# Gated recurrent mixer with a routed top-2 mixture-of-experts layer

A Trainium2 kernel in raw Bass, and a series of changes to it. Each change is traced through the code, then its result is given.

The kernel runs five engine programs ordered by explicit semaphores. Norm steps load `x` in pairs of batches, normalise it into `xn` and compute router logits, while gpsimd streams expert weights through `stage` and the scalar and gpsimd engines split them into hi and lo halves in `gu_w` and `dn_w`. The vector engine's `route` turns the logits of each of two groups into `rows`, by which gpsimd scatters tokens into DRAM sorted by expert. The sync engine feeds quads of four 128-row tiles to the expert loop and stores the results, which gpsimd gathers back per batch for the final combination. The buffer `work` is shared in turn by `stage`, `gate`, `silu_h`, `x_quad` and `y_quad`, so counts such as `s_wlo` decide when it changes hands.

## The inputs

The reference program's inputs, by name, type and shape:

~~~text
L0_attn_x: float32 [16, 512, 128]
L0_attn_norm_gamma: float32 [128]
L0_attn_norm_beta: float32 [128]
L0_attn_in_w: float32 [128, 512]
L0_attn_in_b: float32 [512]
L0_attn_dw_w: float32 [256, 7]
L0_attn_dw_b: float32 [256]
L0_attn_log_decay: float32 [256]
L0_attn_mix_w: float32 [256, 256]
L0_attn_mix_b: float32 [256]
L0_attn_out_w: float32 [256, 128]
L0_attn_out_b: float32 [128]
L0_ffn_Wr: float32 [128, 8]
L0_ffn_Wg: float32 [8, 128, 512]
L0_ffn_Wu: float32 [8, 128, 512]
L0_ffn_Wd: float32 [8, 512, 128]
~~~

## The kernel

This version passes the check below. Parts that the changes do not touch are left out, as marked.

~~~python
import concourse.bass as bass
from concourse import mybir
from contextlib import ExitStack
def recurrent_moe_block(nc, x, gamma, beta, in_w, in_b, dw_w, dw_b, log_decay, mix_w, mix_b,
                        out_w, out_b, w_route, w_gate, w_up, w_down, out):
    F32, F32R, I32, U32 = mybir.dt.float32, mybir.dt.float32r, mybir.dt.int32, mybir.dt.uint32
    ALU, ACT, AX = mybir.AluOpType, mybir.ActivationFunctionType, mybir.AxisListType
    P = 128
    B, T, D = x.shape
    H = in_w.shape[1] // 2
    K = dw_w.shape[1]
    E, _, HID = w_gate.shape
    TOPK = 2
    PAD = K - 1
    CB = H // P
    HB = HID // P
    S = T // P
    NS = B * S
    GROUPS = 2
    BG, SG = B // GROUPS, NS // GROUPS
    QT = 4
    NT = -(-(SG * TOPK + E - 1) // 8) * 8
    NQ = NT // QT
    TILES = GROUPS * NT
    EPS = 1e-5
    DEPTH_SCALE = 1.0 / (12 ** 0.5)
    HEAD = 5
    RING = 4
    x_v = x.rearrange("b (j p) d -> b p j d", p=P)
    out_v = out.rearrange("b (j p) d -> b p j d", p=P)
    sorted_x = [nc.dram_tensor(f"sorted_x{g}", [NT * P, D], F32, kind="Internal").ap()
                for g in range(GROUPS)]
    sorted_y = [nc.dram_tensor(f"sorted_y{g}", [NT * P, D], F32, kind="Internal").ap()
                for g in range(GROUPS)]
    sx_v = [v.rearrange("(q p s) d -> q p (s d)", p=P, s=QT) for v in sorted_x]
    sy_v = [v.rearrange("(q p s) d -> q p (s d)", p=P, s=QT) for v in sorted_y]
    ctx = ExitStack()
    with ctx:
        def sb(name, shape, dt=F32):
            return ctx.enter_context(nc.sbuf_tensor(name, shape, dt))
        def sem(name):
            return ctx.enter_context(nc.semaphore(name))
        xn = sb("xn", [P, NS * D])
        gu_w = sb("gu_w", [P, E * 2 * 2 * HID], F32R)
        dn_w = sb("dn_w", [P, E * 2 * HB * D], F32R)
        inw = sb("inw", [P, 2, 2 * H], F32R)
        mixw = sb("mixw", [P, 2, CB, H], F32R)
        outw = sb("outw", [P, 2, CB, D], F32R)
# ... lines 49 to 51 left out
        logits = sb("logits", [P, NS * E])
        rows = sb("rows", [P, TOPK, NS], U32)
        rw = sb("rw", [P, TOPK, NS])
        tile_expert = sb("tile_expert", [P, TILES], I32)
        var_n = sb("var_n", [P, NS])
        params = sb("params", [P, 64])
# ... lines 58 to 65 left out
        outb_f = sb("outb_f", [1, D])
        work = sb("work", [P, 6 * HID])
        stage = work[:, :].rearrange("p (r n) -> p r n", r=2)
        silu_h = work[:, 0:2 * HID].rearrange("p (r n) -> p r n", r=2)
        x_quad = work[:, 2 * HID:4 * HID].rearrange("p (r n) -> p r n", r=2)
        y_quad = work[:, 4 * HID:6 * HID].rearrange("p (r n) -> p r n", r=2)
        gate = work[:, 0:2 * HID].rearrange("p (c t) -> p c t", c=CB)
# ... lines 73 to 88 left out
        def scratch(*shape):
            n = 1
            for s in shape:
                n *= s
            v = ga[:, at[0]:at[0] + n]
            at[0] += n
            assert at[0] <= RING * S * TOPK * D
            return v if len(shape) == 1 else v.rearrange("p (a b) -> p a b", a=shape[0])
# ... lines 97 to 112 left out
        banks = [ctx.enter_context(nc.psum_tensor(f"bank{k}", [P, 512], F32)) for k in range(8)]
# ... lines 114 to 190 left out
            def __init__(self, engine, counter):
                self.engine, self.counter, self.base, self.n = engine, counter, 0, 0
            def __call__(self, instruction, wait=True):
                self.n += 1
                instruction.then_inc(self.counter, 1)
                if wait:
                    self.engine.wait_ge(self.counter, self.base + self.n)
        XW = 2 * S
        NORM_STEPS = B // 2
        GW = SG * E
        def experts_schedule(first, step, last):
            for k in range(8):
                step(k, k, True)
            with first(1, TILES // 8 - 1) as it:
                for k in range(8):
                    step(it * 8 + k, k, False)
            for k in range(8):
                step(TILES - 8 + k, k, True)
            for k in range(last):
                step(TILES + k, k, True)
        @block.sync
        def _(sp):
            def load_x(step_, par):
                for h in range(2):
                    sp.dma_start(x_in[par].rearrange("p (h j d) -> p h j d", h=2, d=D)[:, h],
                                 x_v[bass.ds(2 * step_ + h, 1)].rearrange("a p j d -> (a p) j d")
                                 ).then_inc(s_x[par], 16)
            load_x(0, 0)
            for dst, src in ((route_w[:, :], w_route),
# ... lines 220 to 225 left out
                             (mixb_c, mix_b.rearrange("(c p) -> p c", p=P)),
                             (ld_c, log_decay.rearrange("(c p) -> p c", p=P)),
                             (outb_f[:, :], out_b.rearrange("(a d) -> a d", a=1))):
                with nc.allow_non_contiguous_dma(reason="a few small parameters"):
                    sp.dma_start(dst, src).then_inc(s_params, 16)
            sp.dma_start(inw_raw, in_w).then_inc(s_mixraw, 16)
            sp.dma_start(mixw_raw.rearrange("p (c n) -> p c n", c=CB),
                         mix_w.rearrange("(c p) n -> p c n", p=P)).then_inc(s_mixraw, 16)
            sp.dma_start(outw_raw.rearrange("p (c n) -> p c n", c=CB),
                         out_w.rearrange("(c p) n -> p c n", p=P)).then_inc(s_mixraw, 16)
            load_x(1, 1)
            sp.wait_ge(s_zero, 1)
            zeros = hhl[:, 0, 0, :].bitcast(F32)
            for g in range(GROUPS):
                sp.dma_start(sx_v[g].rearrange("q p n -> p q n"),
                             zeros.rearrange("p (a n) -> p a n", a=1).to_broadcast([P, NQ, HID])
                             ).then_inc(s_zeroed, 16)
            with sp.Fori(1, NORM_STEPS // 2) as it:
                for par in range(2):
                    transposed = sp.snap(4 * it + 2 * par - 2)
                    sp.wait_ge(s_xnc, 2 * it + par - 1)
                    sp.wait_ge(s_xt, transposed)
                    load_x(2 * it + par, par)
            def quad_in(g, q, slot, reuse):
                if reuse:
                    sp.wait_ge(s_fx, (g * NQ + q - 1) * QT)
                sp.dma_start(x_quad[:, slot, :],
                             sx_v[g][bass.ds(q, 1)].rearrange("a p n -> (a p) n")
                             ).then_inc(s_q[slot], 16)
            def quad_out(g, q, slot):
                sp.wait_ge(s_fye, (g * NQ + q + 1) * QT)
                sp.dma_start(sy_v[g][bass.ds(q, 1)].rearrange("a p n -> (a p) n"),
                             y_quad[:, slot, :]).then_inc(s_yst[slot], 16)
            sp.wait_ge(s_wlo, 2 * E)
            for g in range(GROUPS):
                sp.wait_ge(s_scb, (g + 1) * BG)
                for slot in range(2):
                    quad_in(g, slot, slot, g > 0)
                    if g:
                        quad_out(g - 1, NQ - 2 + slot, slot)
                with sp.Fori(1, NQ // 2) as it:
                    for slot in range(2):
                        quad_in(g, 2 * it + slot, slot, True)
                        quad_out(g, 2 * it + slot - 2, slot)
            for slot in range(2):
                quad_out(GROUPS - 1, NQ - 2 + slot, slot)
            def batch_in(b):
                sp.dma_start(x_back.rearrange("p (j d) -> p j d", d=D),
                             x_v[bass.ds(b, 1)].rearrange("a p j d -> (a p) j d")
                             ).then_inc(s_xb, 16)
            def batch_out(b):
                sp.wait_ge(s_fin, b + 1)
                sp.dma_start(out_v[bass.ds(b, 1)].rearrange("a p j d -> (a p) j d"),
                             x_back.rearrange("p (j d) -> p j d", d=D)).then_inc(s_out, 16)
            batch_in(0)
            with sp.Fori(1, B) as b:
                batch_out(b - 1)
                sp.wait_ge(s_out, 16 * b)
                batch_in(b)
            batch_out(B - 1)
            sp.wait_ge(s_out, 16 * B)
        @block.gpsimd
        def _(pool):
            nc.gpsimd.memset(hhl[:, 0, 0, :].bitcast(F32), 0.0
                             ).then_inc(s_zero, 1)
            nc.gpsimd.memset(ident[:, :], 0.0).then_inc(s_const, 1)
            nc.gpsimd.memset(tri_f, 1.0).then_inc(s_tri, 1)
            pool.wait_ge(s_const, 1)
            nc.gpsimd.affine_select(out=ident[:, :], in_=ident[:, :], compare_op=ALU.not_equal,
                                    fill=1.0, base=0, pattern=[[-1, P]], channel_multiplier=1
                                    ).then_inc(s_const, 1)
            pool.wait_ge(s_tri, 1)
            nc.gpsimd.affine_select(out=tri_f[:, 0:P], in_=tri_f[:, 0:P], compare_op=ALU.is_ge,
                                    fill=0.0, base=-1, pattern=[[1, P]], channel_multiplier=-1
                                    ).then_inc(s_tri, 1)
            def load_expert(e, par):
                pool.dma_start(stage[:, par, 0:HID],
                               w_gate[bass.ds(e, 1)].rearrange("a p n -> (a p) n")
                               ).then_inc(s_w[par], 16)
                pool.dma_start(stage[:, par, HID:2 * HID],
                               w_up[bass.ds(e, 1)].rearrange("a p n -> (a p) n")
                               ).then_inc(s_w[par], 16)
                pool.dma_start(stage[:, par, 2 * HID:3 * HID].rearrange("p (h c) -> p h c", c=D),
                               w_down[bass.ds(e, 1)].rearrange("a (h p) c -> (a p) h c", p=P)
                               ).then_inc(s_w[par], 16)
            def split_expert(e, par):
                pool.wait_ge(s_whi, 2 * (e + 1))
                hi = gu_w[:, bass.ds(e * 4 * HID, 2 * HID)].bitcast(F32)
                lo = gu_w[:, bass.ds(e * 4 * HID + 2 * HID, 2 * HID)]
                nc.gpsimd.tensor_tensor(out=lo, in0=stage[:, par, 0:2 * HID], in1=hi,
                                        op=ALU.subtract).then_inc(s_wlo, 1)
                hi = dn_w[:, bass.ds(e * 2 * HID, HID)].bitcast(F32)
                lo = dn_w[:, bass.ds(e * 2 * HID + HID, HID)]
                nc.gpsimd.tensor_tensor(out=lo, in0=stage[:, par, 2 * HID:3 * HID], in1=hi,
                                        op=ALU.subtract).then_inc(s_wlo, 1)
            load_expert(0, 0)
            load_expert(1, 1)
            with pool.Fori(0, E // 2 - 1) as it:
                for par in range(2):
                    split_expert(2 * it + par, par)
                    pool.wait_ge(s_wlo, 2 * (2 * it + par + 1))
                    load_expert(2 * it + par + 2, par)
            def scatter(g):
                pool.wait_ge(s_place, g + 1)
                pool.wait_ge(s_xnc, (g + 1) * NORM_STEPS // GROUPS)
                if g == 0:
                    pool.wait_ge(s_zeroed, 32)
                for b in range(g * BG, (g + 1) * BG):
                    for t in range(b * S, (b + 1) * S):
                        for k in range(TOPK):
                            pool.indirect_dma_start(
                                sorted_x[g], bass.IndirectOffsetOnAxis(ap=rows[:, k, t:t + 1], axis=0),
                                xn[:, t * D:(t + 1) * D], None).then_inc(s_sc[b % 2], 16)
                    if b > g * BG:
                        confirm(s_sc, s_scb, b - 1)
                confirm(s_sc, s_scb, (g + 1) * BG - 1)
            def confirm(landed, batches, b):
                pool.wait_ge(landed[b % 2], 16 * TOPK * S * (b // 2 + 1))
                pool.sem_inc(batches, 1)
            for par in range(2):
                split_expert(E - 2 + par, par)
            scatter(0)
            scatter(1)
            for b in range(B):
                if b % BG == 0:
                    for slot in range(2):
                        pool.wait_ge(s_yst[slot], 16 * (b // BG + 1) * NQ // 2)
                if b == 0:
                    pool.wait_ge(s_mw, 1)
                if b >= RING:
                    pool.wait_ge(s_fin, b - RING + 1)
                for j in range(S):
                    for k in range(TOPK):
                        t, slot = b * S + j, ((b % RING) * S + j) * TOPK + k
                        pool.indirect_dma_start(
                            ga[:, slot * D:(slot + 1) * D], None, sorted_y[b // BG],
                            bass.IndirectOffsetOnAxis(ap=rows[:, k, t:t + 1], axis=0)
                        ).then_inc(s_gt[b % 2], 16)
                if b >= 1:
                    confirm(s_gt, s_gtb, b - 1)
            confirm(s_gt, s_gtb, B - 1)
        @block.scalar
        def _(act):
            def norm_step(s, par, first, with_experts=False):
                act.wait_ge(s_var, s + 1)
                act.activation(std, var_eps, ACT.Sqrt).then_inc(s_std, 1)
                for n in range(2 if with_experts else 0):
                    act.wait_ge(s_w[n], 48 * (s + 1))
                    act.activation(gu_w[:, bass.ds((2 * s + n) * 4 * HID, 2 * HID)],
                                   stage[:, n, 0:2 * HID], ACT.Copy).then_inc(s_whi, 1)
                    act.activation(dn_w[:, bass.ds((2 * s + n) * 2 * HID, HID)],
                                   stage[:, n, 2 * HID:3 * HID], ACT.Copy).then_inc(s_whi, 1)
                act.wait_ge(s_xnr, s + 1)
                act.activation(xn[:, bass.ds(s * XW * D, XW * D)], x_in[par], ACT.Copy
                               ).then_inc(s_xnc, 1)
                for h in range(2):
                    act.wait_ge(s_xt, 2 * s + h + 1)
                    if not first:
                        act.wait_ge(s_lg, 2 * s + h - 1)
                    act.activation(xn_t[h], banks[h][:, :], ACT.Copy).then_inc(s_xte, 1)
                for h in range(2):
                    act.wait_ge(s_lg, 2 * s + h + 1)
                    act.activation(logits[:, bass.ds((2 * s + h) * S * E, S * E)],
                                   banks[2 + h][:, 0:S * E], ACT.Copy).then_inc(s_lge, 1)
            def route(g):
                act.wait_ge(s_gap, g + 1)
                for k, sign in enumerate((1.0, -1.0)):
                    act.activation(rw[:, k, g * SG:(g + 1) * SG], gap, ACT.Sigmoid, scale=sign
                                   ).then_inc(s_sig, 1)
                act.wait_ge(s_nv, g + 1)
                act.activation(max1, var_n[:, g * SG:(g + 1) * SG], ACT.Sqrt).then_inc(s_nsd, 1)
            norm_step(0, 0, True, True)
            norm_step(1, 1, False, True)
            with act.Fori(1, NORM_STEPS // 4) as it:
                for par in range(2):
                    norm_step(2 * it + par, par, False, True)
            assert NORM_STEPS // GROUPS * 2 == E
            route(0)
            with act.Fori(NORM_STEPS // 4, NORM_STEPS // 2) as it:
                for par in range(2):
                    norm_step(2 * it + par, par, False)
            route(1)
            act.wait_ge(s_params, 16 * 9)
            act.activation(decay_c, ld_c, ACT.Sigmoid).then_inc(s_dec, 1)
            def make_z(b, first):
                if first:
                    act.wait_ge(s_xnc, NORM_STEPS)
                    act.wait_ge(s_xt, 2 * NORM_STEPS)
                    act.wait_ge(s_mw, 1)
                else:
                    act.wait_ge(s_zt, b)
                for j in range(S):
                    last = act.activation(z[:, j * D:(j + 1) * D],
                                          xn[:, bass.ds((b * S + j) * D, D)], ACT.Copy,
                                          scale=var_n[:, bass.ds(b * S + j, 1)])
                last.then_inc(s_z, 1)
                act.wait_ge(s_zt, b + 1)
                if not first:
                    act.wait_ge(s_g, 2 * b)
                act.activation(zhl[:, 0, :], banks[0][:, :], ACT.Copy).then_inc(s_zh, 1)
            def v_out(b, c, first):
                act.wait_ge(s_v, 2 * b + c + 1)
                if not first:
                    act.wait_ge(s_yl, 2 * b + c - 1)
                act.activation(vpad[:, c, PAD:PAD + T], banks[1 + c][:, :], ACT.Identity,
                               bias=bias_c[:, CB + c:CB + c + 1]).then_inc(s_ve, 1)
            def tap_and_gate(b, first):
                for c in range(CB):
                    act.wait_ge(s_ve, 2 * b + c + 1)
                    if not first:
                        act.wait_ge(s_gvl, 2 * b + c - 1)
                    act.activation(acc[:, c * T:(c + 1) * T], vpad[:, c, 0:T], ACT.Identity,
                                   scale=dww_c[:, c * K:c * K + 1], bias=addb_c[:, c:c + 1]
                                   ).then_inc(s_t0, 1)
                if first:
                    act.wait_ge(s_wlo, 2 * E)
                for c in range(CB):
                    act.wait_ge(s_g, 2 * b + c + 1)
                    act.activation(gate[:, c, :], banks[3 + c][:, :], ACT.Sigmoid,
                                   bias=bias_c[:, c:c + 1]).then_inc(s_ge, 1)
            def mixer_a(b, first):
                make_z(b, first)
                for c in range(CB):
                    v_out(b, c, first)
                tap_and_gate(b, first)
            def mixer_b(b, more, with_final):
                if more:
                    make_z(b + 1, False)
                for c in range(CB):
                    act.wait_ge(s_y, 2 * b + c + 1)
                    if not (isinstance(b, int) and b == 0):
                        act.wait_ge(s_o, b)
                    act.activation(chl[:, 0, c, :], vpad[:, c, PAD:PAD + T], ACT.Copy
                                   ).then_inc(s_yh, 1)
                if more:
# ... lines 461 to 463 left out
                for c in range(CB):
                    act.wait_ge(s_gv, 2 * b + c + 1)
                    act.activation(chl[:, 0, c, :], acc[:, c * T:(c + 1) * T], ACT.Copy
                                   ).then_inc(s_gvh, 1)
                if with_final:
# ... lines 469 to 471 left out
            def final(b):
                act.wait_ge(s_fc, b + 1)
                v = ga[:, bass.ds((b % RING) * S * TOPK * D, S * TOPK * D)] \
                    .rearrange("p (j k d) -> p j k d", j=S, k=TOPK)[:, :, 0, :]
                act.activation(v, v, ACT.Silu).then_inc(s_fsi, 1)
# ... lines 477 to 481 left out
            def expert_step(i, k, ends):
# ... lines 483 to 497 left out
                if not ends or 0 <= old < TILES:
                    slot, sub = ((k - 2) // QT) % 2, (k - 2) % QT
                    act.wait_ge(s_fy, old + 1)
                    if sub == 0 and (not ends or old >= 2 * QT):
                        act.wait_ge(s_yst[slot], 16 * (old // (2 * QT)) if ends
                                    else 2 * (old - 4 * slot))
                    act.activation(y_quad[:, slot, sub * D:(sub + 1) * D], banks[7][:, 0:D],
                                   ACT.Copy).then_inc(s_fye, 1)
            def x_hi(i, par, ends):
                act.wait_ge(s_fx, i + 1)
                if not ends or i >= 2:
                    act.wait_ge(s_fu, i - 1)
                act.activation(xhl[:, par, 0, :], banks[0][:, 0:P], ACT.Copy).then_inc(s_fxh, 1)
            act.wait_ge(s_gv, 2 * HEAD)
            x_hi(0, 0, True)
            experts_schedule(act.Fori, expert_step, 2)
            act.wait_ge(s_ft, TILES)
            make_z(HEAD, False)
            for c in range(CB):
# ... lines 517 to 524 left out
        def _(dve):
            V = nc.vector
# ... lines 527 to 536 left out
            NORM_LINKS = 12
            def norm_step(s, par):
                norm.base, norm.n = s * NORM_LINKS, 0
                xs = x_in[par]
                dve.wait_ge(s_x[par], 32 * ((s - par) // 2 + 1) if isinstance(s, int)
                            else 16 * (s - par) + 32)
                for j in range(XW):
                    last = V.bn_stats(stats[:, j, :], xs[:, j * D:(j + 1) * D])
                norm(last)
                mean, var = meanvar[:, 0, :], meanvar[:, 1, :]
                V.tensor_tensor(out=mean, in0=stats[:, :, 1], in1=stats[:, :, 4], op=ALU.add)
                V.tensor_tensor(out=newton, in0=stats[:, :, 1], in1=stats[:, :, 4],
                                op=ALU.subtract)
                norm(V.tensor_tensor(out=var, in0=stats[:, :, 2], in1=stats[:, :, 5], op=ALU.add))
                V.tensor_scalar(out=mean, in0=mean, scalar1=0.5, scalar2=None, op0=ALU.mult)
                norm(V.tensor_tensor(out=newton, in0=newton, in1=newton, op=ALU.mult))
                norm(V.scalar_tensor_tensor(out=var, in0=newton, scalar=D / 4, in1=var,
                                            op0=ALU.mult, op1=ALU.add))
                norm(V.tensor_scalar(out=var, in0=var, scalar1=1.0 / D, scalar2=None,
                                     op0=ALU.mult))
                V.tensor_scalar(out=var_eps, in0=var, scalar1=EPS, scalar2=None,
                                op0=ALU.add).then_inc(s_var, 1)
                dve.wait_ge(s_std, s + 1)
                norm(V.reciprocal(rstd, std))
                norm(V.tensor_tensor(out=newton, in0=rstd, in1=rstd, op=ALU.mult))
                norm(V.tensor_tensor(out=newton, in0=newton, in1=var_eps, op=ALU.mult))
                norm(V.tensor_scalar(out=newton, in0=newton, scalar1=-0.5, scalar2=1.5,
                                     op0=ALU.mult, op1=ALU.add))
                norm(V.tensor_tensor(out=rstd, in0=rstd, in1=newton, op=ALU.mult))
                for j in range(XW):
                    last = V.tensor_scalar(out=xs[:, j * D:(j + 1) * D],
                                           in0=xs[:, j * D:(j + 1) * D],
                                           scalar1=mean[:, j:j + 1], scalar2=rstd[:, j:j + 1],
                                           op0=ALU.subtract, op1=ALU.mult)
                last.then_inc(s_xnr, 1)
                norm(V.tensor_tensor(out=newton, in0=rstd, in1=rstd, op=ALU.mult))
                norm(V.tensor_tensor(out=var_n[:, bass.ds(s * XW, XW)], in0=newton,
                                     in1=var, op=ALU.mult))
                assert norm.n == NORM_LINKS
            link = Linked(dve, s_r)
            def by_tile(a, n=E):
                return a.rearrange("p (t a) -> p t a", a=1).to_broadcast([P, SG, n])
            def pick(values, largest, marks):
                link(V.tensor_reduce(out=largest, in_=values, axis=AX.X, op=ALU.max))
                link(V.tensor_tensor(out=same, in0=values, in1=by_tile(largest), op=ALU.is_equal))
                link(V.tensor_tensor(out=same, in0=same,
                                     in1=ramp.rearrange("p (a e) -> p a e", a=1)
                                     .to_broadcast([P, SG, E]), op=ALU.mult))
                link(V.tensor_reduce(out=code_max, in_=same, axis=AX.X, op=ALU.max))
                link(V.tensor_tensor(out=marks, in0=same, in1=by_tile(code_max), op=ALU.is_equal))
            def route(g):
                lg = logits[:, g * GW:(g + 1) * GW].rearrange("p (t e) -> p t e", e=E)
                dve.wait_ge(s_lge, (g + 1) * BG)
                pick(lg, max1, first_e)
                link(V.scalar_tensor_tensor(out=rest, in0=first_e, scalar=-3e38, in1=lg,
                                            op0=ALU.mult, op1=ALU.add))
                pick(rest, max2, second_e)
                V.tensor_tensor(out=picked.rearrange("p (t e) -> p t e", e=E), in0=first_e,
                                in1=second_e, op=ALU.add).then_inc(s_pick, 1)
                V.tensor_tensor(out=gap, in0=max1, in1=max2, op=ALU.subtract).then_inc(s_gap, 1)
                link(V.tensor_scalar(out=var_n[:, g * SG:(g + 1) * SG],
                                     in0=var_n[:, g * SG:(g + 1) * SG], scalar1=EPS, scalar2=None,
                                     op0=ALU.add))
                dve.sem_inc(s_nv, 1)
                dve.wait_ge(s_cnt, g + 1)
                link(V.tensor_copy(per_tile, banks[4][:, 0:GW].rearrange("p (t e) -> p e t", e=E)))
                flat = [v.rearrange("p e t -> p (e t)") for v in (per_tile, running, before)]
                link(V.tensor_tensor_scan(out=flat[1], data0=ones_f.to_broadcast([P, GW]),
                                          data1=flat[0], initial=0.0, op0=ALU.mult, op1=ALU.add))
                link(V.tensor_tensor(out=flat[2], in0=flat[1], in1=flat[0], op=ALU.subtract))
                link(V.tensor_tensor(out=n_e, in0=running[:, :, SG - 1], in1=before[:, :, 0],
                                     op=ALU.subtract))
                link(V.tensor_scalar(out=ints[:, 0:E], in0=n_e, scalar1=float(P - 1), scalar2=None,
                                     op0=ALU.add))
                link(V.tensor_scalar(out=ints[:, 0:E], in0=ints[:, 0:E], scalar1=7, scalar2=None,
                                     op0=ALU.arith_shift_right))
                link(V.tensor_copy(tiles_e, ints[:, 0:E]))
                link(V.tensor_tensor_scan(out=ends_e, data0=ones_f.to_broadcast([P, E]),
                                          data1=tiles_e, initial=0.0, op0=ALU.mult, op1=ALU.add))
                link(V.tensor_tensor(out=base_e, in0=ends_e, in1=tiles_e, op=ALU.subtract))
                link(V.scalar_tensor_tensor(out=base_e, in0=base_e, scalar=float(P),
                                            in1=before[:, :, 0], op0=ALU.mult, op1=ALU.subtract))
                link(V.tensor_tensor(out=place, in0=before,
                                     in1=base_e.rearrange("p (e a) -> p e a", a=1)
                                     .to_broadcast([P, E, SG]), op=ALU.add))
                link(V.tensor_tensor(out=place, in0=place,
                                     in1=banks[5][:, 0:GW].rearrange("p (t e) -> p e t", e=E),
                                     op=ALU.add))
                for k, marks in enumerate((first_e, second_e)):
                    link(V.tensor_tensor(out=same, in0=marks,
                                         in1=place.rearrange("p e t -> p t e"), op=ALU.mult))
                    link(V.tensor_reduce(out=code_max, in_=same, axis=AX.X, op=ALU.add))
                    i0, i1, i2 = (ints[:, n * SG:(n + 1) * SG] for n in range(3))
                    link(V.tensor_copy(i0, code_max))
                    link(V.tensor_scalar(out=i1, in0=i0, scalar1=P - 1, scalar2=2,
                                         op0=ALU.bitwise_and, op1=ALU.logical_shift_left))
                    link(V.tensor_scalar(out=i2, in0=i0, scalar1=7, scalar2=QT - 1,
                                         op0=ALU.logical_shift_right, op1=ALU.bitwise_and))
                    link(V.tensor_scalar(out=i0, in0=i0, scalar1=9, scalar2=9,
                                         op0=ALU.logical_shift_right, op1=ALU.logical_shift_left))
                    link(V.tensor_tensor(out=i0, in0=i0, in1=i1, op=ALU.bitwise_or))
                    link(V.tensor_tensor(out=rows[:, k, g * SG:(g + 1) * SG], in0=i0.bitcast(U32),
                                         in1=i2.bitcast(U32), op=ALU.bitwise_or))
                dve.sem_inc(s_place, 1)
                link(V.tensor_tensor_scan(out=tile_no, data0=ones_f.to_broadcast([P, NT]),
                                          data1=ones_f.to_broadcast([P, NT]), initial=0.0,
                                          op0=ALU.mult, op1=ALU.add))
                link(V.tensor_tensor(out=past,
                                     in0=ends_e.rearrange("p (a e) -> p a e", a=1)
                                     .to_broadcast([P, NT, E]),
                                     in1=tile_no.rearrange("p (t a) -> p t a", a=1)
                                     .to_broadcast([P, NT, E]), op=ALU.is_lt))
                link(V.tensor_reduce(out=n_past, in_=past, axis=AX.X, op=ALU.add))
                link(V.tensor_scalar(out=tile_expert[:, g * NT:(g + 1) * NT], in0=n_past,
                                     scalar1=float(E - 1), scalar2=None, op0=ALU.min))
                dve.wait_ge(s_sig, 2 * (g + 1))
                both = rw[:, :, g * SG:(g + 1) * SG]
# ... lines 654 to 684 left out
            link(V.tensor_copy(outb[:, 2, :], ones_f[0:1, :].to_broadcast([1, D])))
            dve.wait_ge(s_lg, 2 * NORM_STEPS)
            link(V.memset(vpad[:, :, 0:PAD], 0.0))
            dve.sem_inc(s_mw, 1)
            steps = Linked(dve, s_c)
            MIXER_LINKS = CB * (K - 1) + 2 * CB
            def z_lo(b, first):
                dve.wait_ge(s_zh, b + 1)
                if not first:
                    dve.wait_ge(s_g, 2 * b)
                V.tensor_tensor(out=zhl[:, 1, :], in0=banks[0][:, :], in1=zhl[:, 0, :].bitcast(F32),
                                op=ALU.subtract).then_inc(s_zl, 1)
            def conv(b, c):
                dve.wait_ge(s_t0, 2 * b + c + 1)
                a = acc[:, c * T:(c + 1) * T]
                for k in range(1, K):
                    steps(V.scalar_tensor_tensor(out=a, in0=vpad[:, c, k:k + T],
                                                 scalar=dww_c[:, c * K + k:c * K + k + 1], in1=a,
                                                 op0=ALU.mult, op1=ALU.add))
            def scan(b, c):
                v = vpad[:, c, PAD:PAD + T]
                V.tensor_tensor_scan(out=v, data0=decay_c[:, c:c + 1].to_broadcast([P, T]),
                                     data1=v, initial=0.0, op0=ALU.mult, op1=ALU.add
                                     ).then_inc(s_y, 1)
            def split(b, c, src, ready, done):
                dve.wait_ge(ready, 2 * b + c + 1)
                V.tensor_tensor(out=chl[:, 1, c, :], in0=src, in1=chl[:, 0, c, :].bitcast(F32),
                                op=ALU.subtract).then_inc(done, 1)
            def s_out(b):
                dve.wait_ge(s_o, b + 1)
                dve.wait_ge(s_scb, b + 1)
                v = xn[:, bass.ds(b * S * D, S * D)]
                V.tensor_tensor(out=v, in0=v, in1=banks[7][:, :], op=ALU.add).then_inc(s_s, 1)
            def mixer_b(b, more, with_final):
                steps.base, steps.n = b * MIXER_LINKS, 0
# ... lines 720 to 758 left out
            def finish(b):
                combine_steps.base, combine_steps.n = b * 2 + 1, 0
                dve.wait_ge(s_fsi, b + 1)
                dve.wait_ge(s_s, b + 1)
                v = ga[:, bass.ds((b % RING) * S * TOPK * D, S * TOPK * D)] \
                    .rearrange("p (j k d) -> p j k d", j=S, k=TOPK)[:, :, 0, :]
                s_b = xn[:, bass.ds(b * S * D, S * D)].rearrange("p (j d) -> p j d", d=D)
                combine_steps(V.tensor_tensor(out=v, in0=v, in1=s_b, op=ALU.mult))
                dve.wait_ge(s_xb, 16 * (b + 1))
                xb = x_back.rearrange("p (j d) -> p j d", d=D)
                V.tensor_tensor(out=xb, in0=xb, in1=v, op=ALU.add).then_inc(s_fin, 1)
            dve.wait_ge(s_dec, 1)
            z_lo(0, True)
# ... lines 772 to 775 left out
            def x_lo(i, par):
                dve.wait_ge(s_fxh, i + 1)
                V.tensor_tensor(out=xhl[:, par, 1, :], in0=banks[0][:, 0:P],
                                in1=xhl[:, par, 0, :].bitcast(F32), op=ALU.subtract
                                ).then_inc(s_fxl, 1)
# ... lines 781 to 805 left out
        def _(pe):
            mm = nc.tensor.matmul
            def three(out_ps, stat, mov, start, stop):
                mm(out_ps, stat[0], mov[0], start=start, stop=False)
                mm(out_ps, stat[0], mov[1], start=False, stop=False)
                return mm(out_ps, stat[1], mov[0], start=False, stop=stop)
            def norm_step(s, par, first):
                pe.wait_ge(s_xnr, s + 1)
                for h in range(2):
                    if not first:
                        pe.wait_ge(s_xte, 2 * s + h - 1)
                    for j in range(S):
                        t = h * S + j
                        last = nc.tensor.transpose(banks[h][:, j * P:(j + 1) * P],
                                                   x_in[par][:, t * D:(t + 1) * D], ident[:, :])
                    last.then_inc(s_xt, 1)
                for h in range(2):
                    pe.wait_ge(s_xte, 2 * s + h + 1)
                    if not first:
                        pe.wait_ge(s_lge, 2 * s + h - 1)
                    for j in range(S):
                        last = mm(banks[2 + h][:, j * E:(j + 1) * E], xn_t[h][:, j * P:(j + 1) * P],
                                  route_w[:, :], start=True, stop=True)
                    last.then_inc(s_lg, 1)
            def count(g):
                pe.wait_ge(s_pick, g + 1)
                if g:
                    pe.wait_ge(s_place, g)
                mm(banks[4][:, 0:GW], ones_r, picked, start=True, stop=True)
                mm(banks[5][:, 0:GW], tri, picked, start=True, stop=True).then_inc(s_cnt, 1)
# ... lines 836 to 852 left out
            last.then_inc(s_bmm, 1)
            def z_turn(b, first):
                pe.wait_ge(s_z, b + 1)
                if first:
                    pe.wait_ge(s_mw, 1)
                else:
                    pe.wait_ge(s_zl, b)
                for j in range(S):
                    last = nc.tensor.transpose(banks[0][:, j * P:(j + 1) * P],
                                               z[:, j * D:(j + 1) * D], ident[:, :])
                last.then_inc(s_zt, 1)
            def project(b, first):
                pe.wait_ge(s_zl, b + 1)
                for kind, done, emptied, bank in ((1, s_v, s_ve, 1), (0, s_g, s_ge, 3)):
                    for c in range(CB):
                        if not first:
                            pe.wait_ge(emptied, 2 * b + c - 1)
                        n = (kind * CB + c) * P
                        three(banks[bank + c][:, :], [inw[:, l, n:n + P] for l in range(2)],
                              [zhl[:, l, :] for l in range(2)], True, True).then_inc(done, 1)
# ... lines 873 to 900 left out
            def x_turn(i, k, ends):
                slot, sub = (k // QT) % 2, k % QT
                if sub == 0:
                    pe.wait_ge(s_q[slot], 16 * (i // (2 * QT) + 1) if ends
                               else 2 * (i - 4 * slot) + 16)
                if not ends or i >= 1:
                    pe.wait_ge(s_fxl, i)
                nc.tensor.transpose(banks[0][:, 0:P], x_quad[:, slot, sub * P:(sub + 1) * P],
                                    ident[:, :]).then_inc(s_fx, 1)
            def expert_step(i, k, ends):
                if k == 0:
# ... lines 912 to 936 left out
                if not ends or 0 <= i - 2 < TILES:
# ... lines 938 to 940 left out
                    if not ends or i - 2 >= 1:
                        pe.wait_ge(s_fye, i - 2)
                    for n in range(HB):
                        last = three(banks[7][:, 0:D],
# ... lines 945 to 948 left out
            experts = {}
            pe.wait_ge(s_wlo, 2 * E)
            pe.wait_ge(s_s, HEAD)
            x_turn(0, 0, True)
            experts_schedule(pe.Fori, expert_step, 2)
            pe.wait_ge(s_fye, TILES)
            z_turn(HEAD, False)
            project(HEAD, False)
# ... lines 957 to 959 left out
_INS = ['L0_attn_x', 'L0_attn_norm_gamma', 'L0_attn_norm_beta', 'L0_attn_in_w', 'L0_attn_in_b',
        'L0_attn_dw_w', 'L0_attn_dw_b', 'L0_attn_log_decay', 'L0_attn_mix_w', 'L0_attn_mix_b',
        'L0_attn_out_w', 'L0_attn_out_b', 'L0_ffn_Wr', 'L0_ffn_Wg', 'L0_ffn_Wu', 'L0_ffn_Wd']
def kernel(**inputs):
# ... lines 964 to 969 left out
    for name in _INS:
        a = _np.ascontiguousarray(inputs[name])
        arrays[f"in_{name}_dram"] = a
        args.append(nc.dram_tensor(f"in_{name}_dram", a.shape, _mybir.dt.from_np(a.dtype),
                                   kind="ExternalInput").ap())
    shape = arrays["in_L0_attn_x_dram"].shape
    args.append(nc.dram_tensor("out_dram", shape, _mybir.dt.float32, kind="ExternalOutput").ap())
# ... lines 977 to 980 left out
~~~

## The check

Each version is built for the chip and then run in the instruction-level simulator with its race detector on. The run must end, and the outputs must be finite and agree with the reference within bounds. A version can fail by a data race (a PSUM bank conflict among them), a semaphore race, a deadlock, NaN or inf, wrong values, a read of memory that it has not written, or a refusal by the build. The simulator fills memory that was never written with NaN and refuses most reads of bytes that still belong to an earlier tile.

## Change 1, to the kernel above

~~~diff
--- before.py
+++ after.py
@@ -28,12 +28,10 @@
     RING = 4
     x_v = x.rearrange("b (j p) d -> b p j d", p=P)
     out_v = out.rearrange("b (j p) d -> b p j d", p=P)
-    sorted_x = [nc.dram_tensor(f"sorted_x{g}", [NT * P, D], F32, kind="Internal").ap()
-                for g in range(GROUPS)]
-    sorted_y = [nc.dram_tensor(f"sorted_y{g}", [NT * P, D], F32, kind="Internal").ap()
-                for g in range(GROUPS)]
-    sx_v = [v.rearrange("(q p s) d -> q p (s d)", p=P, s=QT) for v in sorted_x]
-    sy_v = [v.rearrange("(q p s) d -> q p (s d)", p=P, s=QT) for v in sorted_y]
+    sorted_x = nc.dram_tensor("sorted_x", [TILES * P, D], F32, kind="Internal").ap()
+    sorted_y = nc.dram_tensor("sorted_y", [TILES * P, D], F32, kind="Internal").ap()
+    sx_v = sorted_x.rearrange("(q p s) d -> q p (s d)", p=P, s=QT)
+    sy_v = sorted_y.rearrange("(q p s) d -> q p (s d)", p=P, s=QT)
     ctx = ExitStack()
     with ctx:
         def sb(name, shape, dt=F32):
@@ -236,39 +234,41 @@
             load_x(1, 1)
             sp.wait_ge(s_zero, 1)
             zeros = hhl[:, 0, 0, :].bitcast(F32)
-            for g in range(GROUPS):
-                sp.dma_start(sx_v[g].rearrange("q p n -> p q n"),
-                             zeros.rearrange("p (a n) -> p a n", a=1).to_broadcast([P, NQ, HID])
-                             ).then_inc(s_zeroed, 16)
+            for half in range(2):
+                sp.dma_start(sx_v[half * GROUPS * NQ // 2:(half + 1) * GROUPS * NQ // 2]
+                             .rearrange("q p n -> p q n"),
+                             zeros.rearrange("p (a n) -> p a n", a=1)
+                             .to_broadcast([P, GROUPS * NQ // 2, HID])).then_inc(s_zeroed, 16)
             with sp.Fori(1, NORM_STEPS // 2) as it:
                 for par in range(2):
                     transposed = sp.snap(4 * it + 2 * par - 2)
                     sp.wait_ge(s_xnc, 2 * it + par - 1)
                     sp.wait_ge(s_xt, transposed)
                     load_x(2 * it + par, par)
-            def quad_in(g, q, slot, reuse):
+            def quad_in(q, slot, reuse):
                 if reuse:
-                    sp.wait_ge(s_fx, (g * NQ + q - 1) * QT)
-                sp.dma_start(x_quad[:, slot, :],
-                             sx_v[g][bass.ds(q, 1)].rearrange("a p n -> (a p) n")
+                    sp.wait_ge(s_fx, (q - 1) * QT)
+                sp.dma_start(x_quad[:, slot, :], sx_v[bass.ds(q, 1)].rearrange("a p n -> (a p) n")
                              ).then_inc(s_q[slot], 16)
-            def quad_out(g, q, slot):
-                sp.wait_ge(s_fye, (g * NQ + q + 1) * QT)
-                sp.dma_start(sy_v[g][bass.ds(q, 1)].rearrange("a p n -> (a p) n"),
-                             y_quad[:, slot, :]).then_inc(s_yst[slot], 16)
+            def quad_out(q, slot):
+                sp.wait_ge(s_fye, (q + 1) * QT)
+                sp.dma_start(sy_v[bass.ds(q, 1)].rearrange("a p n -> (a p) n"), y_quad[:, slot, :]
+                             ).then_inc(s_yst[slot], 16)
             sp.wait_ge(s_wlo, 2 * E)
-            for g in range(GROUPS):
-                sp.wait_ge(s_scb, (g + 1) * BG)
+            sp.wait_ge(s_scb, BG)
+            quad_in(0, 0, False)
+            quad_in(1, 1, False)
+            with sp.Fori(1, NQ // 2) as it:
                 for slot in range(2):
-                    quad_in(g, slot, slot, g > 0)
-                    if g:
-                        quad_out(g - 1, NQ - 2 + slot, slot)
-                with sp.Fori(1, NQ // 2) as it:
-                    for slot in range(2):
-                        quad_in(g, 2 * it + slot, slot, True)
-                        quad_out(g, 2 * it + slot - 2, slot)
+                    quad_in(2 * it + slot, slot, True)
+                    quad_out(2 * it + slot - 2, slot)
+            sp.wait_ge(s_scb, 2 * BG)
+            with sp.Fori(NQ // 2, NQ) as it:
+                for slot in range(2):
+                    quad_in(2 * it + slot, slot, True)
+                    quad_out(2 * it + slot - 2, slot)
             for slot in range(2):
-                quad_out(GROUPS - 1, NQ - 2 + slot, slot)
+                quad_out(GROUPS * NQ - 2 + slot, slot)
             def batch_in(b):
                 sp.dma_start(x_back.rearrange("p (j d) -> p j d", d=D),
                              x_v[bass.ds(b, 1)].rearrange("a p j d -> (a p) j d")
@@ -334,7 +334,7 @@
                     for t in range(b * S, (b + 1) * S):
                         for k in range(TOPK):
                             pool.indirect_dma_start(
-                                sorted_x[g], bass.IndirectOffsetOnAxis(ap=rows[:, k, t:t + 1], axis=0),
+                                sorted_x, bass.IndirectOffsetOnAxis(ap=rows[:, k, t:t + 1], axis=0),
                                 xn[:, t * D:(t + 1) * D], None).then_inc(s_sc[b % 2], 16)
                     if b > g * BG:
                         confirm(s_sc, s_scb, b - 1)
@@ -342,9 +342,9 @@
             def confirm(landed, batches, b):
                 pool.wait_ge(landed[b % 2], 16 * TOPK * S * (b // 2 + 1))
                 pool.sem_inc(batches, 1)
+            scatter(0)
             for par in range(2):
                 split_expert(E - 2 + par, par)
-            scatter(0)
             scatter(1)
             for b in range(B):
                 if b % BG == 0:
@@ -358,7 +358,7 @@
                     for k in range(TOPK):
                         t, slot = b * S + j, ((b % RING) * S + j) * TOPK + k
                         pool.indirect_dma_start(
-                            ga[:, slot * D:(slot + 1) * D], None, sorted_y[b // BG],
+                            ga[:, slot * D:(slot + 1) * D], None, sorted_y,
                             bass.IndirectOffsetOnAxis(ap=rows[:, k, t:t + 1], axis=0)
                         ).then_inc(s_gt[b % 2], 16)
                 if b >= 1:
@@ -616,6 +616,8 @@
                 link(V.tensor_tensor(out=base_e, in0=ends_e, in1=tiles_e, op=ALU.subtract))
                 link(V.scalar_tensor_tensor(out=base_e, in0=base_e, scalar=float(P),
                                             in1=before[:, :, 0], op0=ALU.mult, op1=ALU.subtract))
+                link(V.tensor_scalar(out=base_e, in0=base_e, scalar1=float(g * NT * P),
+                                     scalar2=None, op0=ALU.add))
                 link(V.tensor_tensor(out=place, in0=before,
                                      in1=base_e.rearrange("p (e a) -> p e a", a=1)
                                      .to_broadcast([P, E, SG]), op=ALU.add))
~~~

The per-group DRAM buffers become one sorted_x and one sorted_y, base_e gains a g * NT * P offset, the sync loops run over all quads, and scatter(0) precedes the last two split_expert calls. Two things are to be checked: whether indirect DMAs on sorted_x and sorted_y stay ordered or disjoint against quad_in and quad_out, and whether scatter(0)'s waits can be met before those split_expert calls.

Quad q of `sx_v` and `sy_v` is rows 512q to 512q+511. The `rows` steps keep bits 9 and up of a place, and `NT` is a multiple of 8, so `float(g * NT * P)` moves group 1 by whole quads, into NQ to 2NQ-1. Quads below NQ are read after `sp.wait_ge(s_scb, BG)`, the others after `sp.wait_ge(s_scb, 2 * BG)`. `confirm` raises `s_scb` only when a batch's scatters have landed. Gathers with b below BG wait for NQ/2 stores on each `s_yst[slot]`, all of group 0, while later stores fill other quads. Every pair is ordered or disjoint.

`scatter(0)` waits for `s_place`, for `s_xnc` at half of NORM_STEPS and for `s_zeroed` at 32. The loop above it has issued the last `load_expert`, so the `s_w` waits of those norm steps are met. The vector engine's `route` raises `s_place` after `s_lge` and `s_cnt`. The zeroing DMAs, 16 counts each, precede `sp.wait_ge(s_wlo, 2 * E)`. All three waits are met without the last two splits.

Verdict: it passes the check.

Result: the version passed the check.

## Change 2, on top of change 1

~~~diff
--- before.py
+++ after.py
@@ -233,7 +233,7 @@
                          out_w.rearrange("(c p) n -> p c n", p=P)).then_inc(s_mixraw, 16)
             load_x(1, 1)
             sp.wait_ge(s_zero, 1)
-            zeros = hhl[:, 0, 0, :].bitcast(F32)
+            zeros = dn_w[:, (E - 1) * 2 * HID:(E - 1) * 2 * HID + HID].bitcast(F32)
             for half in range(2):
                 sp.dma_start(sx_v[half * GROUPS * NQ // 2:(half + 1) * GROUPS * NQ // 2]
                              .rearrange("q p n -> p q n"),
@@ -241,9 +241,8 @@
                              .to_broadcast([P, GROUPS * NQ // 2, HID])).then_inc(s_zeroed, 16)
             with sp.Fori(1, NORM_STEPS // 2) as it:
                 for par in range(2):
-                    transposed = sp.snap(4 * it + 2 * par - 2)
                     sp.wait_ge(s_xnc, 2 * it + par - 1)
-                    sp.wait_ge(s_xt, transposed)
+                    sp.wait_ge(s_xt, 2 * (2 * it + par - 1))
                     load_x(2 * it + par, par)
             def quad_in(q, slot, reuse):
                 if reuse:
@@ -286,7 +285,7 @@
             sp.wait_ge(s_out, 16 * B)
         @block.gpsimd
         def _(pool):
-            nc.gpsimd.memset(hhl[:, 0, 0, :].bitcast(F32), 0.0
+            nc.gpsimd.memset(dn_w[:, (E - 1) * 2 * HID:(E - 1) * 2 * HID + HID].bitcast(F32), 0.0
                              ).then_inc(s_zero, 1)
             nc.gpsimd.memset(ident[:, :], 0.0).then_inc(s_const, 1)
             nc.gpsimd.memset(tri_f, 1.0).then_inc(s_tri, 1)
@@ -366,15 +365,15 @@
             confirm(s_gt, s_gtb, B - 1)
         @block.scalar
         def _(act):
-            def norm_step(s, par, first, with_experts=False):
+            def norm_step(s, par, first):
                 act.wait_ge(s_var, s + 1)
                 act.activation(std, var_eps, ACT.Sqrt).then_inc(s_std, 1)
-                for n in range(2 if with_experts else 0):
-                    act.wait_ge(s_w[n], 48 * (s + 1))
-                    act.activation(gu_w[:, bass.ds((2 * s + n) * 4 * HID, 2 * HID)],
-                                   stage[:, n, 0:2 * HID], ACT.Copy).then_inc(s_whi, 1)
-                    act.activation(dn_w[:, bass.ds((2 * s + n) * 2 * HID, HID)],
-                                   stage[:, n, 2 * HID:3 * HID], ACT.Copy).then_inc(s_whi, 1)
+                act.wait_ge(s_w[par], 48 * ((s - par) // 2 + 1) if isinstance(s, int)
+                            else 24 * (s - par) + 48)
+                act.activation(gu_w[:, bass.ds(s * 4 * HID, 2 * HID)], stage[:, par, 0:2 * HID],
+                               ACT.Copy).then_inc(s_whi, 1)
+                act.activation(dn_w[:, bass.ds(s * 2 * HID, HID)], stage[:, par, 2 * HID:3 * HID],
+                               ACT.Copy).then_inc(s_whi, 1)
                 act.wait_ge(s_xnr, s + 1)
                 act.activation(xn[:, bass.ds(s * XW * D, XW * D)], x_in[par], ACT.Copy
                                ).then_inc(s_xnc, 1)
@@ -394,13 +393,13 @@
                                    ).then_inc(s_sig, 1)
                 act.wait_ge(s_nv, g + 1)
                 act.activation(max1, var_n[:, g * SG:(g + 1) * SG], ACT.Sqrt).then_inc(s_nsd, 1)
-            norm_step(0, 0, True, True)
-            norm_step(1, 1, False, True)
+            norm_step(0, 0, True)
+            norm_step(1, 1, False)
             with act.Fori(1, NORM_STEPS // 4) as it:
                 for par in range(2):
-                    norm_step(2 * it + par, par, False, True)
-            assert NORM_STEPS // GROUPS * 2 == E
+                    norm_step(2 * it + par, par, False)
             route(0)
+            act.wait_ge(s_zeroed, 32)
             with act.Fori(NORM_STEPS // 4, NORM_STEPS // 2) as it:
                 for par in range(2):
                     norm_step(2 * it + par, par, False)
@@ -437,8 +436,6 @@
                     act.activation(acc[:, c * T:(c + 1) * T], vpad[:, c, 0:T], ACT.Identity,
                                    scale=dww_c[:, c * K:c * K + 1], bias=addb_c[:, c:c + 1]
                                    ).then_inc(s_t0, 1)
-                if first:
-                    act.wait_ge(s_wlo, 2 * E)
                 for c in range(CB):
                     act.wait_ge(s_g, 2 * b + c + 1)
                     act.activation(gate[:, c, :], banks[3 + c][:, :], ACT.Sigmoid,
~~~

The zero source and its memset move to dn_w, norm_step copies one expert per step, a wait on s_zeroed is added, and the snap and tap_and_gate's s_wlo wait go. Two things are to be checked: whether every split_expert read of stage is ordered before gate is written over work, and whether the zeroing DMAs have read the dn_w slice before norm_step overwrites it.

`stage` row 0 is the first 3 * HID columns of `work`, and `gate` is `work[:, 0:2 * HID]`, on top of `stage[:, 0, 0:2 * HID]`. `split_expert(E - 2, 0)` reads those columns, behind `scatter(0)` in the gpsimd program. It waits for `s_whi` at 2 * (E - 1), raised in norm step E-2. The gate activations now wait for `s_g`: `project` raises it after `s_zl`, `z_lo` raises that after `s_zh`, and `make_z(0, True)` begins from `s_xnc`, `s_xt` and `s_mw`. This chain carries no count of `s_wlo`.

The scalar engine can thus finish its norm steps and write `gate` while gpsimd still waits in `scatter(0)` for its BG * S * TOPK scatters. The split can then read sigmoid values as weights, as its `s_whi` wait reaches no further than the hi copies of norm step E-2.

At the second place, the memset raises `s_zero`, two DMAs give 32 counts, and `act.wait_ge(s_zeroed, 32)` stands before step E-1, so the slice is safe. The inline `s_xt` threshold equals 4 * it + 2 * par - 2. The read of `work` remains unordered against the gate write.

Verdict: it fails with a data race.

Result: the version failed with a data race.

~~~text
RaceCondition: Single-core race (core 0)
READ(work) without proper synchronization with prior op WRITE(work) which is Activation instruction #81, but this READ is only synchronized with Activation instructions through #54.
Prior Instruction I-1461 : ACT Activation wait:S[g_product]>=1 out=[dt.float32@work_set:[[3072, 128], [1, 512]]] in=[dt.float32@bank3_set:[[512, 128], [1, 512]], dt.float32@params_set+6:[[64, 128], [1, 1]], 1, 0] func=ActivationFunctionType.Sigmoid  update:S[gate_ready]++1
Current Instruction I-564 :  PL TensorTensor wait:S[expert_hi]>=14 out=[dt.float32r@gu_w_set+13312:[[16384, 128], [1, 1024]]] in=[dt.float32@work_set:[[3072, 128], [1, 1024]], dt.float32@gu_w_set+12288:[[16384, 128], [1, 1024]]] op=AluOpType.subtract  update:S[expert_lo]++1
~~~

## Change 3, on top of change 1

~~~diff
--- before.py
+++ after.py
@@ -233,7 +233,7 @@
                          out_w.rearrange("(c p) n -> p c n", p=P)).then_inc(s_mixraw, 16)
             load_x(1, 1)
             sp.wait_ge(s_zero, 1)
-            zeros = hhl[:, 0, 0, :].bitcast(F32)
+            zeros = dn_w[:, (E - 1) * 2 * HID:(E - 1) * 2 * HID + HID].bitcast(F32)
             for half in range(2):
                 sp.dma_start(sx_v[half * GROUPS * NQ // 2:(half + 1) * GROUPS * NQ // 2]
                              .rearrange("q p n -> p q n"),
@@ -286,7 +286,7 @@
             sp.wait_ge(s_out, 16 * B)
         @block.gpsimd
         def _(pool):
-            nc.gpsimd.memset(hhl[:, 0, 0, :].bitcast(F32), 0.0
+            nc.gpsimd.memset(dn_w[:, (E - 1) * 2 * HID:(E - 1) * 2 * HID + HID].bitcast(F32), 0.0
                              ).then_inc(s_zero, 1)
             nc.gpsimd.memset(ident[:, :], 0.0).then_inc(s_const, 1)
             nc.gpsimd.memset(tri_f, 1.0).then_inc(s_tri, 1)
@@ -366,15 +366,15 @@
             confirm(s_gt, s_gtb, B - 1)
         @block.scalar
         def _(act):
-            def norm_step(s, par, first, with_experts=False):
+            def norm_step(s, par, first):
                 act.wait_ge(s_var, s + 1)
                 act.activation(std, var_eps, ACT.Sqrt).then_inc(s_std, 1)
-                for n in range(2 if with_experts else 0):
-                    act.wait_ge(s_w[n], 48 * (s + 1))
-                    act.activation(gu_w[:, bass.ds((2 * s + n) * 4 * HID, 2 * HID)],
-                                   stage[:, n, 0:2 * HID], ACT.Copy).then_inc(s_whi, 1)
-                    act.activation(dn_w[:, bass.ds((2 * s + n) * 2 * HID, HID)],
-                                   stage[:, n, 2 * HID:3 * HID], ACT.Copy).then_inc(s_whi, 1)
+                act.wait_ge(s_w[par], 48 * ((s - par) // 2 + 1) if isinstance(s, int)
+                            else 24 * (s - par) + 48)
+                act.activation(gu_w[:, bass.ds(s * 4 * HID, 2 * HID)], stage[:, par, 0:2 * HID],
+                               ACT.Copy).then_inc(s_whi, 1)
+                act.activation(dn_w[:, bass.ds(s * 2 * HID, HID)], stage[:, par, 2 * HID:3 * HID],
+                               ACT.Copy).then_inc(s_whi, 1)
                 act.wait_ge(s_xnr, s + 1)
                 act.activation(xn[:, bass.ds(s * XW * D, XW * D)], x_in[par], ACT.Copy
                                ).then_inc(s_xnc, 1)
@@ -394,13 +394,13 @@
                                    ).then_inc(s_sig, 1)
                 act.wait_ge(s_nv, g + 1)
                 act.activation(max1, var_n[:, g * SG:(g + 1) * SG], ACT.Sqrt).then_inc(s_nsd, 1)
-            norm_step(0, 0, True, True)
-            norm_step(1, 1, False, True)
+            norm_step(0, 0, True)
+            norm_step(1, 1, False)
             with act.Fori(1, NORM_STEPS // 4) as it:
                 for par in range(2):
-                    norm_step(2 * it + par, par, False, True)
-            assert NORM_STEPS // GROUPS * 2 == E
+                    norm_step(2 * it + par, par, False)
             route(0)
+            act.wait_ge(s_zeroed, 32)
             with act.Fori(NORM_STEPS // 4, NORM_STEPS // 2) as it:
                 for par in range(2):
                     norm_step(2 * it + par, par, False)
~~~

The zero source and its memset move to the last expert's dn_w slice, and the scalar engine's norm_step copies one expert in every step, with a wait on s_zeroed after route(0). Two things are to be checked: whether the zeroing DMAs finish reading that slice before norm_step writes it, and whether the s_w[par] thresholds match the loads of expert s and can always be reached.

The memset of the last expert's hi slice is first in the gpsimd program and raises `s_zero`. The sync engine waits for it, then issues two DMAs of 16 counts each on `s_zeroed`. `norm_step` now writes `dn_w` at `s * 2 * HID`. The version it starts from asserts `NORM_STEPS // GROUPS * 2 == E`, so the steps before `route(0)` touch experts 0 to E//2-1. Step E-1 lies behind `act.wait_ge(s_zeroed, 32)`, the full count, so both reads of the slice are over.

Each `load_expert` adds 3 * 16 = 48 to `s_w[par]`, and expert s is load (s - par) // 2 + 1 of its parity. `24 * (s - par) + 48` is the same number. For s of 2 and more, gpsimd issues load s after splitting expert s-2, which needs `s_whi` at 2 * (s - 1), raised by norm step s-2 at two copies a step. For its weights, step s needs no later step. The last load precedes `scatter(0)`, so both final steps get their weights, and `act.wait_ge(s_wlo, 2 * E)` still guards `gate`.

Verdict: it passes the check.

Result: the version passed the check.

## Change 4, on top of change 1

~~~diff
--- before.py
+++ after.py
@@ -241,9 +241,8 @@
                              .to_broadcast([P, GROUPS * NQ // 2, HID])).then_inc(s_zeroed, 16)
             with sp.Fori(1, NORM_STEPS // 2) as it:
                 for par in range(2):
-                    transposed = sp.snap(4 * it + 2 * par - 2)
                     sp.wait_ge(s_xnc, 2 * it + par - 1)
-                    sp.wait_ge(s_xt, transposed)
+                    sp.wait_ge(s_xt, 2 * (2 * it + par - 1))
                     load_x(2 * it + par, par)
             def quad_in(q, slot, reuse):
                 if reuse:
@@ -342,9 +341,9 @@
             def confirm(landed, batches, b):
                 pool.wait_ge(landed[b % 2], 16 * TOPK * S * (b // 2 + 1))
                 pool.sem_inc(batches, 1)
-            scatter(0)
             for par in range(2):
                 split_expert(E - 2 + par, par)
+            scatter(0)
             scatter(1)
             for b in range(B):
                 if b % BG == 0:
~~~

The snapped s_xt threshold in the sync engine's load loop becomes an inline expression, and scatter(0) moves behind the last two split_expert calls. Two things are to be checked: whether the inline s_xt threshold still holds load_x until the transposes of the previous step in x_in[par] are done, and whether those split_expert calls can finish without anything that scatter(0) signals.

The tensor engine's `norm_step` raises `s_xt` once for each of two values of h, so steps 0 to s-2 give 2 * (s - 1). In the load loop s is 2 * it + par, and `2 * (2 * it + par - 1)` is that number, equal to the old `4 * it + 2 * par - 2`. The count rides on the last of S transposes, and the Trainium skill ("TensorE: Matmul & The Clock Gate") has matmuls complete in program order. `sp.wait_ge(s_xnc, 2 * it + par - 1)` covers the scalar copy of step s-2. `load_x` is held as long as needed.

The last two splits wait for `s_whi` at 2 * (E - 1) and 2 * E, raised in norm step E//2-1 at four counts a step. That step's `s_w[n]` threshold, 48 * (E//2), is reached with the loads issued by the end of `pool.Fori(0, E // 2 - 1)`, ahead of both splits. `scatter(0)` signals `s_sc` and `s_scb`. The vector engine waits for `s_scb` in `s_out`, behind `s_o`, and the mixer that feeds `s_o` begins from `s_xnc` at NORM_STEPS. The sync engine waits for `s_scb` only after its load loop and after `sp.wait_ge(s_wlo, 2 * E)`, so `x` keeps arriving and both splits finish first.

Verdict: it passes the check.

Result: the version passed the check.
